# Cross-attention weighted values rebuilt query-major: a ones column for the denominators, a normalised SBUF tile, a PE transpose before the output projection, and a regrouped GpSimd order

A Trainium2 kernel in raw Bass, reviewed for correctness before it was run.

## The reference

~~~python
import numpy as np
import jax
import jax.numpy as jnp
def _softmax(x, axis=-1):
    return jax.nn.softmax(x, axis=axis)
def _gelu(x):
    return jax.nn.gelu(x, approximate=True)
def _silu(x):
    return jax.nn.silu(x)
def _sigmoid(x):
    return jax.nn.sigmoid(x)
def _layernorm(x, axis=-1, eps=1e-05):
    m = jnp.mean(x, axis=axis, keepdims=True)
    v = jnp.var(x, axis=axis, keepdims=True)
    return (x - m) / jnp.sqrt(v + eps)
def _scatter_add(tgt, idx, src, axis=0):
    return tgt.at[idx].add(src)
def _segment_sum(src, seg, n):
    return jax.ops.segment_sum(src, seg, n)
kernel_name = 'mk_xattn_seq_d2_seqx_r8_e36e69'
def setup_inputs(seed: int=0):
    np.random.seed(seed)
    _w = jnp.asarray
    def _rec_inputs():
        import jax
        import jax.numpy as jnp
        _rk = jax.random.key(seed)
        x = -0.0002928 + 1 * jax.random.normal(jax.random.fold_in(_rk, 1), (64, 128, 128), jnp.float32)
        _lenS = 128 - jax.random.randint(jax.random.fold_in(_rk, 7), (64,), 0, max(1, 128 // 4) + 1, jnp.int32)
        _lenS2 = 77 - jax.random.randint(jax.random.fold_in(_rk, 8), (64,), 0, max(1, 77 // 4) + 1, jnp.int32)
        _ctx_1024P = jax.random.normal(jax.random.fold_in(_rk, 11), (64, 16, 128), jnp.float32)
        _ctx_1024c = jax.random.dirichlet(jax.random.fold_in(_rk, 511), 0.3 * jnp.ones((16,), jnp.float32), (64, 77))
        _ctx_1024t = jnp.einsum('bsk,bkd->bsd', _ctx_1024c, _ctx_1024P)
        _ctx_1024t = _ctx_1024t * jax.lax.rsqrt(jnp.mean(jnp.square(_ctx_1024t)) + 1e-12) * 0.953939
        ctx_1024 = -1.39393e-06 + 0.999914 * (_ctx_1024t + 0.3 * jax.random.normal(jax.random.fold_in(_rk, 611), (64, 77, 128), jnp.float32))
        _validS = jnp.arange(128)[None, :] < _lenS[:, None]
        _validS2 = jnp.arange(77)[None, :] < _lenS2[:, None]
        _causal = jnp.tril(jnp.ones((128, 128), dtype=bool))
        mask_Bx1xSxS2_fk0 = jnp.where(jnp.broadcast_to(_validS2[:, None, None, :], (64, 1, 128, 77)), 0.0, 1.0).astype(jnp.float32)
        return (x, ctx_1024, mask_Bx1xSxS2_fk0)
    x, ctx_1024, mask_Bx1xSxS2_fk0 = _rec_inputs()
    def _L0_xattn_setup():
        import jax, jax.numpy as jnp
        import numpy as np
        ALPHA = 0.5
        SCORES_CLAMP = 50.0
        LN_EPS = 1e-05
        N_HEADS = 16
        key = jax.random.key(seed)
        ks = jax.random.split(key, 16)
        B, Q, K, D = (2, 256, 256, 128)
        s = 1.0 / np.sqrt(D)
        return {'query': jax.random.normal(ks[0], (B, Q, D), jnp.float32), 'key_in': jax.random.normal(ks[1], (B, K, D), jnp.float32), 'mask': jax.random.randint(ks[2], (B, 1, Q, K), 0, 2).astype(jnp.float32), 'Wq': jax.random.normal(ks[3], (D, D), jnp.float32) * s, 'bq': jnp.zeros((D,), jnp.float32), 'Wk': jax.random.normal(ks[4], (D, D), jnp.float32) * s, 'bk': jnp.zeros((D,), jnp.float32), 'Wv': jax.random.normal(ks[5], (D, D), jnp.float32) * s, 'bv': jnp.zeros((D,), jnp.float32), 'Wo': jax.random.normal(ks[6], (D, D), jnp.float32) * s, 'bo': jnp.zeros((D,), jnp.float32), 'gamma': jnp.ones((D,), jnp.float32), 'beta': jnp.zeros((D,), jnp.float32)}
    _L0_xattn_all = _L0_xattn_setup()
    _L0_xattn_in = {k: v for k, v in _L0_xattn_all.items() if k in ('Wq', 'bq', 'Wk', 'bk', 'Wv', 'bv', 'Wo', 'bo', 'gamma', 'beta')}
    del _L0_xattn_all
    def _L1_xattn_setup():
        import jax, jax.numpy as jnp
        import numpy as np
        B, N, DIM = (2, 256, 128)
        HEADS, DH = (16, 64)
        SEG = 64
        NPM = 16
        NM = 16
        DFF = int(DIM * 4 * 2 / 3)
        EPS = 1.1920929e-07
        def rms_norm(x, w):
            return x * jax.lax.rsqrt(jnp.mean(x * x, axis=-1, keepdims=True) + EPS) * w
        key = jax.random.key(seed)
        ks = jax.random.split(key, 10)
        p = lambda i, shape: jax.random.normal(ks[i], shape, jnp.float32) * 0.02
        return {'x': jax.random.normal(ks[0], (B, N, DIM), jnp.float32), 'mem_out': jax.random.normal(ks[1], (B, N, DIM), jnp.float32), 'attn_norm_w': jnp.ones((DIM,), jnp.float32), 'to_qkv_w': p(2, (DIM, 3 * HEADS * DH)), 'to_out_w': p(3, (HEADS * DH, DIM)), 'persist_mem': jax.random.normal(ks[4], (HEADS, NPM, DH), jnp.float32), 'mem_pool_norm_w': jnp.ones((DIM,), jnp.float32), 'to_mem_tokens_w': p(5, (DIM, DIM)), 'ff_norm_w': jnp.ones((DIM,), jnp.float32), 'ff_w1': p(6, (DIM, 2 * DFF)), 'ff_b1': jnp.zeros((2 * DFF,), jnp.float32), 'ff_w2': p(7, (DFF, DIM)), 'ff_b2': jnp.zeros((DIM,), jnp.float32)}
    _L1_xattn_all = _L1_xattn_setup()
    _L1_xattn_in = {k: v for k, v in _L1_xattn_all.items() if k in ('attn_norm_w', 'to_qkv_w', 'to_out_w', 'persist_mem', 'mem_pool_norm_w', 'to_mem_tokens_w', 'ff_norm_w', 'ff_w1', 'ff_b1', 'ff_w2', 'ff_b2')}
    del _L1_xattn_all
    return {'x': x, 'ctx_1024': ctx_1024, 'mask_Bx1xSxS2_fk0': mask_Bx1xSxS2_fk0, 'L0_xattn_Wq': _L0_xattn_in['Wq'], 'L0_xattn_bq': _L0_xattn_in['bq'], 'L0_xattn_Wk': _L0_xattn_in['Wk'], 'L0_xattn_bk': _L0_xattn_in['bk'], 'L0_xattn_Wv': _L0_xattn_in['Wv'], 'L0_xattn_bv': _L0_xattn_in['bv'], 'L0_xattn_Wo': _L0_xattn_in['Wo'], 'L0_xattn_bo': _L0_xattn_in['bo'], 'L0_xattn_gamma': _L0_xattn_in['gamma'], 'L0_xattn_beta': _L0_xattn_in['beta'], 'L1_xattn_attn_norm_w': _L1_xattn_in['attn_norm_w'], 'L1_xattn_to_qkv_w': _L1_xattn_in['to_qkv_w'], 'L1_xattn_to_out_w': _L1_xattn_in['to_out_w'], 'L1_xattn_persist_mem': _L1_xattn_in['persist_mem'], 'L1_xattn_mem_pool_norm_w': _L1_xattn_in['mem_pool_norm_w'], 'L1_xattn_to_mem_tokens_w': _L1_xattn_in['to_mem_tokens_w'], 'L1_xattn_ff_norm_w': _L1_xattn_in['ff_norm_w'], 'L1_xattn_ff_w1': _L1_xattn_in['ff_w1'], 'L1_xattn_ff_b1': _L1_xattn_in['ff_b1'], 'L1_xattn_ff_w2': _L1_xattn_in['ff_w2'], 'L1_xattn_ff_b2': _L1_xattn_in['ff_b2']}
def reference(x, ctx_1024, mask_Bx1xSxS2_fk0, L0_xattn_Wq, L0_xattn_bq, L0_xattn_Wk, L0_xattn_bk, L0_xattn_Wv, L0_xattn_bv, L0_xattn_Wo, L0_xattn_bo, L0_xattn_gamma, L0_xattn_beta, L1_xattn_attn_norm_w, L1_xattn_to_qkv_w, L1_xattn_to_out_w, L1_xattn_persist_mem, L1_xattn_mem_pool_norm_w, L1_xattn_to_mem_tokens_w, L1_xattn_ff_norm_w, L1_xattn_ff_w1, L1_xattn_ff_b1, L1_xattn_ff_w2, L1_xattn_ff_b2):
    import jax
    import jax.numpy as jnp
    def _L0_xattn_ref(query, key_in, mask, Wq, bq, Wk, bk, Wv, bv, Wo, bo, gamma, beta):
        import jax, jax.numpy as jnp
        import numpy as np
        ALPHA = 0.5
        SCORES_CLAMP = 50.0
        LN_EPS = 1e-05
        N_HEADS = 16
        B, Qlen, D = query.shape
        Klen = key_in.shape[1]
        H = N_HEADS
        hd = D // H
        q = (query @ Wq + bq).reshape(B, Qlen, H, hd).transpose(0, 2, 1, 3)
        k = (key_in @ Wk + bk).reshape(B, Klen, H, hd).transpose(0, 2, 1, 3)
        v = (key_in @ Wv + bv).reshape(B, Klen, H, hd).transpose(0, 2, 1, 3)
        scores = jnp.einsum('bhqd,bhkd->bhqk', q, k) / jnp.sqrt(jnp.float32(hd))
        scores = ALPHA * (scores * mask) + (1.0 - ALPHA) * scores
        scores = jnp.clip(scores, -SCORES_CLAMP, SCORES_CLAMP)
        attn = jax.nn.softmax(scores, axis=-1)
        context = jnp.einsum('bhqk,bhkd->bhqd', attn, v)
        context = context.transpose(0, 2, 1, 3).reshape(B, Qlen, D)
        out = context @ Wo + bo
        resid = query + out
        mu = jnp.mean(resid, axis=-1, keepdims=True)
        var = jnp.mean(jnp.square(resid - mu), axis=-1, keepdims=True)
        return (resid - mu) * jax.lax.rsqrt(var + LN_EPS) * gamma + beta
    def _L1_xattn_ref(x, mem_out, attn_norm_w, to_qkv_w, to_out_w, persist_mem, mem_pool_norm_w, to_mem_tokens_w, ff_norm_w, ff_w1, ff_b1, ff_w2, ff_b2):
        import jax, jax.numpy as jnp
        import numpy as np
        B, N, DIM = (2, 256, 128)
        HEADS, DH = (16, 64)
        SEG = 64
        NPM = 16
        NM = 16
        DFF = int(DIM * 4 * 2 / 3)
        EPS = 1.1920929e-07
        def rms_norm(x, w):
            return x * jax.lax.rsqrt(jnp.mean(x * x, axis=-1, keepdims=True) + EPS) * w
        b, n, _ = x.shape
        split_heads = lambda t: t.reshape(b, -1, HEADS, DH).transpose(0, 2, 1, 3)
        pooled = rms_norm(mem_out.mean(axis=1), mem_pool_norm_w)
        mem_tok = jnp.broadcast_to((pooled @ to_mem_tokens_w)[:, None, :], (b, NM, DIM))
        _, k_c, v_c = jnp.split(mem_tok @ to_qkv_w, 3, axis=-1)
        k_extra, v_extra = (split_heads(k_c), split_heads(v_c))
        xn = rms_norm(x, attn_norm_w)
        q, k, v = jnp.split(xn @ to_qkv_w, 3, axis=-1)
        q, k, v = (split_heads(q), split_heads(k), split_heads(v))
        pos = jnp.arange(n)
        inv = 1.0 / 10000.0 ** (jnp.arange(0, DH, 2, dtype=jnp.float32) / DH)
        ang = jnp.repeat(pos[:, None].astype(jnp.float32) * inv[None, :], 2, axis=-1)
        cos, sin = (jnp.cos(ang), jnp.sin(ang))
        def rope(t):
            z = t.reshape(t.shape[:-1] + (-1, 2))
            rh = jnp.stack([-z[..., 1], z[..., 0]], axis=-1).reshape(t.shape)
            return t * cos + rh * sin
        q, k = (rope(q), rope(k))
        pm = jnp.broadcast_to(persist_mem[None], (b, HEADS, NPM, DH))
        kf = jnp.concatenate([k_extra, pm, k], axis=2)
        vf = jnp.concatenate([v_extra, pm, v], axis=2)
        P = NPM + NM
        ki = jnp.arange(kf.shape[2])[None, :]
        qi = pos[:, None]
        causal = qi >= ki - P
        seg = qi // SEG == (ki - P) // SEG
        mask = causal & seg | (ki < P)
        scores = jnp.einsum('bhid,bhjd->bhij', q, kf) * DH ** (-0.5)
        scores = jnp.where(mask[None, None], scores, -1e+30)
        probs = jax.nn.softmax(scores, axis=-1)
        o = jnp.einsum('bhij,bhjd->bhid', probs, vf)
        attn_out = o.transpose(0, 2, 1, 3).reshape(b, n, HEADS * DH) @ to_out_w
        x = x + attn_out
        h = rms_norm(x, ff_norm_w) @ ff_w1 + ff_b1
        a, g = jnp.split(h, 2, axis=-1)
        x = x + jax.nn.silu(g) * a @ ff_w2 + ff_b2
        return x
    x = _L0_xattn_ref(x, ctx_1024, mask_Bx1xSxS2_fk0, L0_xattn_Wq, L0_xattn_bq, L0_xattn_Wk, L0_xattn_bk, L0_xattn_Wv, L0_xattn_bv, L0_xattn_Wo, L0_xattn_bo, L0_xattn_gamma, L0_xattn_beta)
    x = _L1_xattn_ref(x, ctx_1024, L1_xattn_attn_norm_w, L1_xattn_to_qkv_w, L1_xattn_to_out_w, L1_xattn_persist_mem, L1_xattn_mem_pool_norm_w, L1_xattn_to_mem_tokens_w, L1_xattn_ff_norm_w, L1_xattn_ff_w1, L1_xattn_ff_b1, L1_xattn_ff_w2, L1_xattn_ff_b2)
    return x
_drawn_inputs = setup_inputs
def setup_inputs(seed=0):
    import zlib
    import numpy as np
    out = dict(_drawn_inputs(seed))
    spreads = {'L0_xattn_bq': (0.0, 0.567),
     'L0_xattn_bk': (0.0, 0.8),
     'L0_xattn_bv': (0.0, 0.1),
     'L0_xattn_bo': (0.0, 0.1),
     'L0_xattn_gamma': (1.0, 0.2),
     'L0_xattn_beta': (0.0, 0.1),
     'L1_xattn_attn_norm_w': (1.0, 0.6),
     'L1_xattn_mem_pool_norm_w': (1.0, 0.6),
     'L1_xattn_ff_norm_w': (1.0, 0.6),
     'L1_xattn_ff_b1': (0.0, 0.8),
     'L1_xattn_ff_b2': (0.0, 0.1)}
    factors = {'L1_xattn_to_mem_tokens_w': 6.439, 'L1_xattn_ff_w1': 4.857, 'L1_xattn_ff_w2': 4.791}
    for name, (base, spread) in spreads.items():
        noise = np.random.default_rng([zlib.crc32(name.encode()), seed]).standard_normal(out[name].shape)
        drawn = base * np.exp(spread * noise) if base else spread * noise
        out[name] = jnp.asarray(drawn.astype(out[name].dtype))
    for name, factor in factors.items():
        out[name] = (out[name] * factor).astype(out[name].dtype)
    return out
~~~

## The kernel before

This version passed the check below.

Parts that the change does not touch are left out, as marked.

~~~python
from contextlib import ExitStack
from functools import partial
import numpy as np
import concourse.bass as bass
from concourse import mybir
ALU = mybir.AluOpType
ACT = mybir.ActivationFunctionType
F32 = mybir.dt.float32
BF16 = mybir.dt.bfloat16
F32R = mybir.dt.float32r
AX_X = mybir.AxisListType.X
B, S, D = 64, 128, 128
S2 = 77
H = 16
HD0 = D // H
GROUP = 4
DH = 64
INNER = H * DH
PAIRS = H // 2
SEG = 64
NSEG = S // SEG
NPM, NM = 16, 16
PRE = 1 + NPM
VROW = HD0 * GROUP + HD0
KEYS = SEG + PRE
VW = DH + 1
DFF = 341
FCH = 3
FROWS = [128, 128, DFF - 256]
LN_EPS, RMS_EPS = 1e-5, 1.1920929e-07
CLAMP = 50.0
BANK = 512
NEG = -1e30
CHUNKS = 4
QK = ("q0", "k0", "q1", "k1")
def banks(ctx, nc, psum, stage, first_bank, n_banks, tasks, same_bank=()):
# ... lines 37 to 39 left out
    fills = [ctx.enter_context(nc.semaphore(f"{stage}_bank{first_bank + n}_filled")) for n in range(n_banks)]
# ... lines 41 to 64 left out
def passed(eng, signal):
    eng.sem_inc(signal, 1)
def first(seq):
    return isinstance(seq, int) and seq == 0
def build(nc, seq_pack, mask_t, ctx_in, cross_pack, cols_pack, rows_pack, to_qkv_w, to_out_w, persist_mem, to_mem_tokens_w, ff_w1, ff_w2,
          c_rope, c_tables, c_select, out):
    with ExitStack() as ctx:
        def sb(name, shape, dt=F32):
            return ctx.enter_context(nc.sbuf_tensor(name, shape, dt))
        def sem(name):
            return ctx.enter_context(nc.semaphore(name))
        psum = ctx.enter_context(nc.psum_tensor("psum", [128, 8, BANK], F32))
        memv_dram = nc.dram_tensor("memv_dram", (B, INNER), F32, kind="Internal").ap()
# ... lines 78 to 86 left out
        BQ, BK, BV, NW, PW, FW = range(6)
# ... lines 88 to 96 left out
        shift_b = sb("shift_b", [128, S], BF16)
        seq_in = sb("seq_in", [128, S + S2 + D])
        xT, ctxT, x_sb = seq_in[:, 0:S], seq_in[:, S:S + S2], seq_in[:, S + S2:]
        maskT = sb("maskT", [S2, S])
        wT = sb("wT", [S2, S])
        xb = sb("xb", [S, D])
        q0T = sb("q0T", [D, S])
        k0T = sb("k0T", [D, S2])
        kmask = sb("kmask", [D, GROUP, S2])
        v0 = sb("v0", [S2, GROUP, GROUP * VROW])
        ones0 = sb("ones0", [S2, GROUP * VROW])
        z0 = sb("z0", [S2, H, S])
        rden0 = sb("rden0", [128, S])
        c0T = sb("c0T", [D, S])
        r0 = sb("r0", [S, D])
        t0g = sb("t0g", [S, D])
        y = sb("y", [S, D])
        ysq = sb("ysq", [S, D])
        xn = sb("xn", [S, D])
        st0 = sb("st0", [S, 16])
        bn0 = sb("bn0", [S, 6])
        y_keep = sb("y_keep", [S, D])
# ... lines 119 to 142 left out
        HALF = (S2 + 1) // 2
# ... lines 144 to 170 left out
        inputs_in = sem("inputs_in")
        wT_ready = sem("wT_ready")
        xb_ready = sem("xb_ready")
        k0_ready = sem("k0_ready")
        qkv0_ready = sem("qkv0_ready")
        kmask_ready = sem("kmask_ready")
        z_ready = sem("z_ready")
        clip_ready = sem("clip_ready")
        exp0_ready = sem("exp0_ready")
        c0T_ready = sem("c0T_ready")
        var0_ready, rstd0_ready = sem("var0_ready"), sem("rstd0_ready")
        ms0_ready, rms0_ready = sem("ms0_ready"), sem("rms0_ready")
        ms1_ready, rms1_ready = sem("ms1_ready"), sem("rms1_ready")
        centred_ready = sem("centred_ready")
        r_ready = sem("r_ready")
        xn_ready = sem("xn_ready")
        cross_step = sem("cross_step")
        ykeep_ready = sem("ykeep_ready")
        xnT_lo_ready = sem("xnT_lo_ready")
# ... lines 190 to 208 left out
        x1b_ready = sem("x1b_ready")
        gate_ready = sem("gate_ready")
        sT_ready = sem("sT_ready")
        tanh_step = sem("tanh_step")
        silu_ready = sem("silu_ready")
        out_ready = sem("out_ready")
        out_stored = sem("out_stored")
        cross_at, cross_fill, cross_filled, cross_free = banks(ctx, nc, psum, "cross", 0, 2, [
            ("qkv", qkv0_ready, 1, 1), *[(f"score{t}", z_ready, t + 1, 4) for t in range(4)],
            ("pv", c0T_ready, 1, 1), ("wo", r_ready, 1, 1)])
        self_at, self_fill, self_filled, self_free = banks(ctx, nc, psum, "self", 2, 4, [
            ("xnT", xnT_lo_ready, 1, 1), ("q0", rope_ready, 1, 4), ("k0", rope_ready, 2, 4), ("v0", v_ready, 1, 2),
            ("q1", rope_ready, 3, 4), ("k1", rope_ready, 4, 4),
            *[(f"{name}T", q_ready if name[0] == "q" else k_ready, int(name[1]) + 1, 2) for name in QK],
            ("v1", v_ready, 2, 2),
            *[(f"max{t}", max_ready, t + 1, 4) for t in range(4)],
            *[(f"score{t}", probs_ready, t + 1, 4) for t in range(4)],
            *[(f"pv{t}", o_ready, t + 1, 4) for t in range(4)]])
        ff_at, ff_fill, ff_filled, ff_free = banks(ctx, nc, psum, "ff", 6, 2, [
# ... lines 228 to 240 left out
        CROSS_WEIGHTS_IN, WEIGHTS_IN = 16 * len(cross_loads), 16 * len(weight_loads)
# ... lines 242 to 256 left out
        def _(sp):
            for dst, src in cross_loads:
                sp.dma_start(dst, src).then_inc(cross_w_in, 16)
            def rest_of_setup():
# ... lines 261 to 267 left out
                for dst, src in weight_loads:
                    sp.dma_start(dst, src).then_inc(w_in, 16)
                sp.wait_ge(zeros_set, 3)
                for s in range(NSEG):
                    sp.dma_start(vall[s][SEG + 1:KEYS, 0:H * VW].rearrange("n (h w) -> n h w", h=H)[:, :, 0:DH],
# ... lines 273 to 277 left out
            def body(c, a, f):
                if c is not None:
                    if not first(c):
                        wait(sp, cross_filled("qkv", c - 1))
                        passed(sp, sp_passed)
                    wait(sp, (xb_ready, c))
# ... lines 284 to 298 left out
                                     memv_dram[bass.ds(a, 1), :].rearrange("b (h d) -> b h d", h=H)).then_inc(memv_in, 16)
                if f is not None and not first(f):
                    store(f - 1)
            pipeline(sp, body, rest_of_setup)
            store(B - 1)
            sp.wait_ge(out_stored, 16 * B)
        @block.gpsimd
        def _(pool):
            nc.gpsimd.memset(nhalf[:], -0.5).then_inc(nhalf_set, 1)
            for t in (v0, ones0, *vall, half_gate, tanh_gate):
                nc.gpsimd.memset(t[:], 0.0).then_inc(zeros_step, 1)
            pool.wait_ge(zeros_step, 6)
            nc.gpsimd.memset(ones0[:].rearrange("k (r w) -> k r w", r=GROUP)[:, :, 0:HD0], 1.0).then_inc(zeros_set, 1)
            for s in range(NSEG):
                nc.gpsimd.memset(vall[s][:, 0:H * VW].rearrange("n (h w) -> n h w", h=H)[:, :, DH:VW], 1.0).then_inc(zeros_step, 1)
            pool.wait_ge(zeros_step, 8)
            for s in range(NSEG):
                mem_col = vall[s][SEG:SEG + 1, 0:H * VW].rearrange("n (h w) -> n h w", h=H)[:, :, DH:VW]
                nc.gpsimd.memset(mem_col, float(NM)).then_inc(zeros_set, 1)
            pool.wait_ge(setup_dve, 1)
            def body(c, a, f):
                def rotated(name):
                    pool.wait_ge(rope_ready, a * 4 + (QK.index(name) + 1))
                    sl = columns(name)
                    nc.gpsimd.tensor_tensor(ra[:, sl], ra[:, sl], rb[:, sl], ALU.add).then_inc(rot_ready, 1)
                def clamped(t):
                    lim = CLAMP * float(HD0) ** 0.5
                    zt = z0[:, 4 * t:4 * t + 4, :]
                    pool.wait_ge(z_ready, c * 4 + (t + 1))
                    passed(pool, pool_passed)
                    nc.gpsimd.tensor_scalar(zt, zt, lim, -lim, ALU.min, ALU.max).then_inc(clip_ready, 1)
                if c is not None:
                    pool.wait_ge(k0_ready, c + 1)
                    nc.gpsimd.tensor_tensor(kmask[:], headmask.unsqueeze(2).broadcast_to([D, GROUP, S2]),
                                            k0T[:].unsqueeze(1).broadcast_to([D, GROUP, S2]), ALU.mult).then_inc(kmask_ready, 1)
                if f is not None:
                    pool.wait_ge(ms1_ready, f + 1)
                    nc.gpsimd.tensor_tensor(st1[:, 2:3], st1[:, 0:1], nhalf[:], ALU.pow).then_inc(rms1_ready, 1)
                if a is not None:
                    if first(a):
                        pool.wait_ge(setup_dve, 4)
                        nc.gpsimd.tensor_tensor(pool_st[:, 1:2], pool_st[:, 0:1], nhalf[0:B, :], ALU.pow).then_inc(setup_pool, 1)
                    rotated("q0")
                    rotated("k0")
                if c is not None:
                    clamped(0)
                    clamped(1)
                if a is not None:
                    rotated("q1")
                    rotated("k1")
                if c is not None:
                    clamped(2)
                    clamped(3)
                if a is not None:
                    if first(a):
                        pool.wait_ge(setup_act, 3)
                    else:
                        wait(pool, self_filled("score3", a - 1))
                    mk = memk[:, bass.ds(a, 1), :].rearrange("p b c -> p c b").unsqueeze(2).broadcast_to([128, PAIRS, NSEG, 1])
                    nc.gpsimd.tensor_copy(kall[:, :, :, SEG:SEG + 1], mk).then_inc(memk_ready, 1)
                if f is not None:
                    pool.wait_ge(gate_ready, f + 1)
                    wait(pool, (sT_ready, f))
                    nc.gpsimd.tensor_tensor(ug[:], tanh_gate[:], half_gate[:], ALU.mult).then_inc(tanh_step, 1)
                    pool.wait_ge(tanh_step, f + 1)
                    nc.gpsimd.tensor_tensor(ug[:], ug[:], half_gate[:], ALU.add).then_inc(silu_ready, 1)
                if c is not None:
                    pool.wait_ge(inputs_in, c * 32 + 32)
                    wait(pool, (xn_ready, c))
                    nc.gpsimd.tensor_tensor(xb[:], x_sb[:], bo_rep[:], ALU.add).then_inc(xb_ready, 1)
                    if first(c):
                        pool.wait_ge(wqkv_hi_ready, 1)
                        nc.gpsimd.tensor_tensor(wqkv_lo[:], wqkv[:], wqkv_hi[:].bitcast(F32), ALU.subtract).then_inc(wqkv_lo_ready, 1)
                if a is not None:
                    pool.wait_ge(xn_ready, a + 1)
                    wait(pool, (x1_ready, a))
                    passed(pool, pool_passed)
                    nc.gpsimd.tensor_scalar(y_keep[:], y[:], 1.0, 0.0, ALU.mult, ALU.add).then_inc(ykeep_ready, 1)
                if f is not None:
                    pool.wait_ge(x1_ready, f + 1)
                    wait(pool, (out_ready, f))
                    nc.gpsimd.tensor_tensor(x1b[:], x1[:], b2_rep[:], ALU.add).then_inc(x1b_ready, 1)
                if c is not None:
                    pool.wait_ge(var0_ready, c + 1)
                    nc.gpsimd.tensor_tensor(st0[:, 3:4], st0[:, 2:3], nhalf[:], ALU.pow).then_inc(rstd0_ready, 1)
                    pool.wait_ge(ms0_ready, c + 1)
                    nc.gpsimd.tensor_tensor(st0[:, 6:7], st0[:, 4:5], nhalf[:], ALU.pow).then_inc(rms0_ready, 1)
            pipeline(pool, body)
        @block.scalar
        def _(act):
            copy = lambda out, in_, **k: nc.scalar.activation(out, in_, ACT.Copy, **k)
            bank = lambda n: psum[:, n, :]
            act.wait_ge(nhalf_set, 1)
            nc.scalar.activation(table_in[:], nhalf[0:1, :], ACT.Exp)
            act.wait_ge(cross_w_in, CROSS_WEIGHTS_IN)
# ... lines 394 to 399 left out
            def memory_tokens():
                act.wait_ge(setup_pe, 3)
                copy(pool_nT[:], bank(6)[:, 0:B], scale=cols[:, PW:PW + 1]).then_inc(setup_act, 1)
                act.wait_ge(setup_pe, 4)
                copy(memT[:], bank(7)[:, 0:B]).then_inc(setup_act, 1)
                act.wait_ge(setup_pe, 5)
                copy(memk[:].rearrange("p b c -> p c b"), bank(6).rearrange("p (c b) -> p c b", c=PAIRS))
                copy(memv[:, 0:BANK], bank(7)[0:B, :], scale=float(NM)).then_inc(setup_act, 1)
                act.wait_ge(setup_pe, 6)
                copy(memv[:, BANK:2 * BANK], bank(6)[0:B, :], scale=float(NM))
                pk = bank(7)[:, 0:PAIRS * NPM].rearrange("p (c n) -> p c n", c=PAIRS)
                for s in range(NSEG):
                    last = copy(kall[:, :, s, SEG + 1:KEYS], pk)
                last.then_inc(setup_act, 1)
            def body(c, a, f):
                def values(t):
                    wait(act, self_filled(f"v{t}", a))
                    for s in range(NSEG):
                        dst = vall[s][0:SEG, VW * 8 * t:VW * 8 * (t + 1)].rearrange("n (h w) -> n h w", h=8)[:, :, 0:DH]
                        last = copy(dst, self_at(f"v{t}")[SEG * s:SEG * (s + 1), :].rearrange("n (h d) -> n h d", h=8))
                    last.then_inc(v_ready, 1)
                def turned(t):
                    wait(act, self_filled(f"q{t}T", a))
                    copy(qT[:, 4 * t:4 * t + 4, :].rearrange("p c i -> p (c i)"), self_at(f"q{t}T")).then_inc(q_ready, 1)
                def heads(t):
                    wait(act, ff_filled(f"oT{t}", f))
                    copy(oT[:, 4 * t:4 * t + 4, :].rearrange("p c s -> p (c s)"), ff_at(f"oT{t}")).then_inc(oT_ready, 1)
                def exp_cross(t):
                    act.wait_ge(clip_ready, c * 4 + (t + 1))
                    zt = z0[:, 4 * t:4 * t + 4, :]
                    nc.scalar.activation(zt, zt, ACT.Exp, scale=float(HD0) ** -0.5).then_inc(exp0_ready, 1)
                if a is not None:
                    wait(act, self_filled("xnT", a))
                    copy(xnT_hi[:], self_at("xnT")[:, 0:S], scale=cols[:, NW:NW + 1]).then_inc(xnT_hi_ready, 1)
                if f is not None:
                    heads(0)
                    heads(1)
                if c is not None:
                    wait(act, cross_filled("qkv", c))
                    p = cross_at("qkv")
                    wait(act, (kmask_ready, c))
                    nc.scalar.activation(k0T[:], p[:, S:S + S2], ACT.Identity, bias=cols[:, BK:BK + 1]).then_inc(k0_ready, 1)
                    nc.scalar.activation(q0T[:], p[:, 0:S], ACT.Identity, bias=cols[:, BQ:BQ + 1])
                    copy(v0[:].rearrange("k g (r w) -> k g r w", r=GROUP)[:, :, :, 0:HD0],
                         p[0:S2, 256:384].rearrange("k (g r d) -> k g r d", g=GROUP, r=GROUP)).then_inc(qkv0_ready, 1)
                if f is not None:
                    wait(act, ff_filled("hnT", f))
                    copy(hnT[:], ff_at("hnT")[:, 0:S], scale=cols[:, FW:FW + 1]).then_inc(hnT_ready, 1)
                if c is not None:
                    act.wait_ge(inputs_in, c * 32 + 32)
                    wait(act, (z_ready, c * 4))
                    copy(wT[:], maskT[:], scale=0.5, bias=0.5).then_inc(wT_ready, 1)
                if c is not None and first(c):
                    act.wait_ge(wqkv_in, 16)
                    copy(wqkv_hi[:], wqkv[:]).then_inc(wqkv_hi_ready, 1)
                if a is not None:
                    if first(a):
                        memory_tokens()
                    values(0)
                if f is not None:
                    wait(act, ff_filled("gate", f))
                    for n in range(FCH):
                        m = FROWS[n]
                        for dst, function in ((tanh_gate, ACT.Tanh), (half_gate, ACT.Identity)):
                            last = nc.scalar.activation(dst[0:m, n, :], ff_at("gate")[0:m, S * n:S * (n + 1)], function,
                                                        scale=0.5, bias=half_bg[0:m, n:n + 1])
                    last.then_inc(gate_ready, 1)
                if a is not None:
                    turned(0)
                if c is not None:
                    exp_cross(0)
                    for t in range(1, 4):
                        exp_cross(t)
                if a is not None:
                    turned(1)
                    values(1)
                    act.wait_ge(shift_filled, a + 1)
                    copy(shift_b[0:2 * H, :], shift_at[0:2 * H, :]).then_inc(shift_ready, 1)
                    for t in range(4):
                        wait(act, self_filled(f"score{t}", a))
                        nc.scalar.activation(probs[:, 4 * t:4 * t + 4, :].rearrange("k n i -> k (n i)"),
                                             self_at(f"score{t}")[0:KEYS, :], ACT.Exp, scale=float(DH) ** -0.5).then_inc(probs_ready, 1)
            pipeline(act, body, rest_of_setup)
        @block.vector
        def _(dve):
            V = nc.vector
            def then(ins, steps_of, name, seq):
                semaphore, done = steps_of
                ins.then_inc(semaphore, 1)
# ... lines 489 to 491 left out
            V.tensor_tensor(bo_rep[:], psum[:, 2, 256:256 + D], bo_rep[:], ALU.add).then_inc(setup_dve, 1)
            dve.wait_ge(zeros_set, 3)
            V.memset(ctx_all[B:2 * B, S2 - HALF:HALF, :], 0.0).then_inc(ctx_sums_step, 1)
            dve.wait_ge(ctx_sums_step, 1)
            def sum_tokens(k):
# ... lines 497 to 505 left out
            def context_means():
                dve.wait_ge(setup_pe, 2)
                V.tensor_scalar(pool_n[:, 0, :], psum[0:B, 7, 0:D], 1.0 / S2, None, ALU.mult).then_inc(setup_dve, 1)
                dve.wait_ge(setup_dve, 3)
                V.tensor_tensor_reduce(out=pool_n[:, 1, :], in0=pool_n[:, 0, :], in1=pool_n[:, 0, :], scale=1.0 / D, scalar=RMS_EPS,
                                       op0=ALU.mult, op1=ALU.add, accum_out=pool_st[:, 0:1]).then_inc(setup_dve, 1)
            def normalised_means():
                dve.wait_ge(setup_pool, 1)
                V.tensor_scalar(pool_n[:, 2, :], pool_n[:, 0, :], pool_st[:, 1:2], None, ALU.mult).then_inc(setup_dve, 1)
            def cast_tables():
                V.tensor_copy(ident_b[:], ident[:])
# ... lines 517 to 519 left out
            def body(c, a, f):
                def rotary(name):
# ... lines 522 to 525 left out
                                    rope[:, 0, :].unsqueeze(1).broadcast_to([S, 8, DH]), ALU.mult)
                    p = self_at(name).rearrange("n (h e t) -> n h e t", h=8, t=2)[:, :, :, ::-1]
                    V.tensor_tensor(rb[:, sl].rearrange("n (h e t) -> n h e t", h=8, t=2), p,
                                    rope[:, 1, :].rearrange("n (e t) -> n e t", t=2).unsqueeze(1).broadcast_to([S, 8, DH // 2, 2]),
                                    ALU.mult).then_inc(rope_ready, 1)
                def masked(t):
                    wait(dve, cross_filled(f"score{t}", c))
                    V.tensor_tensor(z0[:, 4 * t:4 * t + 4, :], cross_at(f"score{t}")[0:S2, :].rearrange("k (h q) -> k h q", h=4),
                                    wT[:].unsqueeze(1).broadcast_to([S2, 4, S]), ALU.mult).then_inc(z_ready, 1)
                def context_sums():
                    wait(dve, cross_filled("pv", c))
                    V.reciprocal(rden0[:], cross_at("pv")[:, S:2 * S]).then_inc(cross_step, 1)
                def context():
                    wait(dve, (cross_step, cross_steps[1]("rden0", c)))
                    V.tensor_tensor(c0T[:], cross_at("pv")[:, 0:S], rden0[:], ALU.mult).then_inc(c0T_ready, 1)
                def normalised(t):
                    wait(dve, self_filled(f"pv{t}", a))
                    p = self_at(f"pv{t}")[:, 0:4 * VW].rearrange("n (h w) -> n h w", h=4)
                    then(V.reciprocal(rden1[:, 4 * t:4 * t + 4].unsqueeze(2), p[:, :, DH:VW]), self_steps, f"rden{t}", a)
                    V.tensor_tensor(o[:].rearrange("i (f n h) d -> i f h n d", f=2, h=2)[:, t // 2, t % 2, :, :], p[:, :, 0:DH],
                                    rden1[:, 4 * t:4 * t + 4].unsqueeze(2).broadcast_to([S, 4, DH]), ALU.mult).then_inc(o_ready, 1)
                if a is not None:
                    dve.wait_ge(xnT_hi_ready, a + 1)
                    V.scalar_tensor_tensor(out=xnT_lo[:], in0=self_at("xnT")[:, 0:S], scalar=cols[:, NW:NW + 1],
                                           in1=xnT_hi[:].bitcast(F32), op0=ALU.mult, op1=ALU.subtract).then_inc(xnT_lo_ready, 1)
                    rotary("q0")
                    if first(a):
# ... lines 553 to 565 left out
                if f is not None:
                    if not first(f):
                        wait(dve, ff_filled("hnT", f - 1))
                    dve.wait_ge(rms1_ready, f + 1)
                    V.tensor_scalar(hn[:], x1[:], st1[:, 2:3], None, ALU.mult).then_inc(hn_ready, 1)
                if a is not None:
                    rotary("q1")
# ... lines 573 to 577 left out
                    for t in range(4):
                        masked(t)
                    if first(c):
                        sum_tokens(2)
                if a is not None:
                    for t in range(2):
                        wait(dve, self_filled(f"k{t}T", a))
                        V.tensor_copy(kall[:, 4 * t:4 * t + 4, :, 0:SEG],
                                      self_at(f"k{t}T").rearrange("p (c s j) -> p c s j", c=4, s=NSEG)).then_inc(k_ready, 1)
                if a is not None:
                    for t in range(4):
                        wait(dve, self_filled(f"max{t}", a))
                        V.reduce_max(mx[:, 4 * t:4 * t + 4], self_at(f"max{t}")[:, 0:4 * KEYS].rearrange("i (n k) -> i n k", n=4),
                                     AX_X).then_inc(max_ready, 1)
                    dve.wait_ge(max_ready, a * 4 + 4)
                    then(V.tensor_scalar(mt[:, 0, :], mx[:], -1.0, None, ALU.mult), self_steps, "hi", a)
                    V.scalar_tensor_tensor(out=mt[:, 1, :], in0=mx[:], scalar=-1.0, in1=mt[:, 0, :],
                                           op0=ALU.mult, op1=ALU.subtract).then_inc(mt_ready, 1)
                if c is not None:
                    context_sums()
                    context()
                if f is not None:
                    wait(dve, ff_filled("lin", f))
                    dve.wait_ge(silu_ready, f + 1)
                    for n in range(FCH):
                        m = FROWS[n]
                        last = V.scalar_tensor_tensor(out=sT[0:m, n, :], in0=ff_at("lin")[0:m, S * n:S * (n + 1)],
                                                      scalar=ff_bias[0:m, 0, n:n + 1], in1=ug[0:m, n, :], op0=ALU.add, op1=ALU.mult)
                    last.then_inc(sT_ready, 1)
                if c is not None:
                    wait(dve, cross_filled("wo", c))
                    dve.wait_ge(xb_ready, c + 1)
                    V.tensor_tensor(r0[:], cross_at("wo")[:, 0:D], xb[:], ALU.add).then_inc(r_ready, 1)
                    dve.wait_ge(r_ready, c + 1)
                    then(V.bn_stats(bn0[:], r0[:]), cross_steps, "bn", c)
                    passed(dve, dve_passed)
                    then(V.bn_aggr(st0[:, 0:2], bn0[:]), cross_steps, "mean", c)
                    V.tensor_scalar(st0[:, 2:3], st0[:, 1:2], LN_EPS, None, ALU.add).then_inc(var0_ready, 1)
                    V.scalar_tensor_tensor(out=t0g[:], in0=r0[:], scalar=st0[:, 0:1], in1=ga_rep[:],
                                           op0=ALU.subtract, op1=ALU.mult).then_inc(centred_ready, 1)
                if c is not None:
                    wait(dve, (ykeep_ready, c))
# ... lines 620 to 632 left out
                if c is not None:
                    if not first(c):
                        wait(dve, self_filled("xnT", c - 1))
                    dve.wait_ge(rms0_ready, c + 1)
                    V.tensor_scalar(xn[:], y[:], st0[:, 6:7], None, ALU.mult).then_inc(xn_ready, 1)
                if a is not None:
                    normalised(1)
# ... lines 640 to 643 left out
        def _(pe):
# ... lines 645 to 651 left out
            def context_means():
                pe.wait_ge(setup_dve, 2)
                mm(bank(7)[0:B, 0:D], stage2[:, SEG:2 * SEG], ctx_sums[:, CHUNKS, :]).then_inc(setup_pe, 1)
            def memory_tokens():
                pe.wait_ge(setup_dve, 5)
                nc.tensor.transpose(bank(6)[:, 0:B], pool_n[:, 2, :], ident[0:B, 0:B]).then_inc(setup_pe, 1)
                pe.wait_ge(setup_act, 1)
                mm(bank(7)[:, 0:B], wmem[:], pool_nT[:]).then_inc(setup_pe, 1)
                pe.wait_ge(setup_act, 2)
                for n in range(PAIRS):
                    mm(bank(6)[:, B * n:B * (n + 1)], wqkv[:, INNER + 128 * n:INNER + 128 * (n + 1)], memT[:])
                mm(bank(7)[0:B, :], memT[:], wqkv[:, 2 * INNER:2 * INNER + BANK]).then_inc(setup_pe, 1)
                pe.wait_ge(setup_act, 3)
                mm(bank(6)[0:B, :], memT[:], wqkv[:, 2 * INNER + BANK:3 * INNER])
                for n in range(PAIRS):
                    last = nc.tensor.transpose(bank(7)[:, NPM * n:NPM * (n + 1)], pm_sb[:, 128 * n:128 * (n + 1)], ident[0:NPM, 0:NPM])
                last.then_inc(setup_pe, 1)
            q_upper = qT[:].bitcast(BF16).rearrange("p c (i t) -> p c i t", t=2)[:, :, :, 1]
            k_upper = kall[:].bitcast(BF16).rearrange("p c s (k t) -> p c s k t", t=2)[:, :, :, :, 1]
            def body(c, a, f):
                def project(name):
# ... lines 673 to 676 left out
                    mm(self_at(name), xnT_hi[:], wqkv_lo[:, w], start=False, stop=False)
                    mm(self_at(name), xnT_lo[:], wqkv_hi[:, w], start=False).then_inc(self_fill(name), 1)
                def cross_scores(*groups):
                    for g in groups:
                        wait(pe, cross_free(f"score{g}", c))
                    for r in range(GROUP):
                        for g in groups:
                            rows = slice(32 * g, 32 * (g + 1))
                            last = mm(cross_at(f"score{g}")[0:S2, S * r:S * (r + 1)], kmask[rows, r, :], q0T[rows, :], start=r == 0)
                            if r == GROUP - 1:
                                last.then_inc(cross_fill(f"score{g}"), 1)
                def weigh_cross(*groups):
                    for r in range(GROUP):
                        window = slice(32 * r, 32 * (r + 1))
                        for g in groups:
                            mm(cross_at("pv")[32 * g:32 * (g + 1), 0:S], v0[:, g, window], z0[:, 4 * g + r, :], start=r == 0)
                        for g in groups:
                            last = mm(cross_at("pv")[32 * g:32 * (g + 1), S:2 * S], ones0[:, window], z0[:, 4 * g + r, :], start=False)
                    return last
                def turn(name):
                    wait(pe, self_free(f"{name}T", a))
                    pe.wait_ge(rot_ready, a * 4 + (QK.index(name) + 1))
                    lo = columns(name).start
                    for n in range(4):
                        last = nc.tensor.transpose(self_at(f"{name}T")[:, 128 * n:128 * (n + 1)],
                                                   ra[:, lo + 128 * n:lo + 128 * (n + 1)], ident[:])
                    last.then_inc(self_fill(f"{name}T"), 1)
                def maxima(half):
                    if half == 1:
# ... lines 706 to 709 left out
                    for n in range(4):
                        for h in range(2):
# ... lines 712 to 716 left out
                            if n == 3:
                                last.then_inc(self_fill(f"max{t}"), 1)
                def scores(half):
                    wait(pe, self_free(f"score{2 * half + 1}", a))
# ... lines 721 to 726 left out
                def less_maxima(t):
                    for n in range(4):
                        last = mm(self_at(f"score{t}")[0:KEYS, S * n:S * (n + 1)], select_b[:, 4 * t + n, :], shift_b[:], start=False)
                    last.then_inc(self_fill(f"score{t}"), 1)
                def weigh(t):
                    for n in range(4):
# ... lines 733 to 765 left out
                if f is not None:
                    wait(pe, ff_free("out", f))
                    for n in range(PAIRS):
                        if n % 4 == 0:
                            pe.wait_ge(oT_ready, f * 2 + (n // 4 + 1))
                        last = mm(ff_at("out")[:, 0:D], oT[:, n, :], wout[:, n, :], start=n == 0, stop=n == PAIRS - 1)
                    last.then_inc(ff_fill("out"), 1)
                if a is not None:
                    project("k0")
# ... lines 775 to 779 left out
                if f is not None:
                    wait(pe, ff_free("hnT", f))
                    pe.wait_ge(hn_ready, f + 1)
                    nc.tensor.transpose(ff_at("hnT")[:, 0:S], hn[:], ident[:]).then_inc(ff_fill("hnT"), 1)
                if c is not None:
                    pe.wait_ge(qkv0_ready, c + 1)
                    pe.wait_ge(kmask_ready, c + 1)
                    cross_scores(0, 1)
                if f is not None:
                    pe.wait_ge(hnT_ready, f + 1)
                    for name, part in (("gate", 1), ("lin", 0)):
                        wait(pe, ff_free(name, f))
                        for n in range(FCH):
                            lo = DFF * part + 128 * n
                            last = mm(ff_at(name)[0:FROWS[n], S * n:S * (n + 1)], w1[:, lo:lo + FROWS[n]], hnT[:])
                        last.then_inc(ff_fill(name), 1)
                if a is not None:
                    turn("q0")
                    turn("k0")
                if c is not None:
                    cross_scores(2, 3)
                if a is not None:
                    turn("q1")
                    project("v1")
                    turn("k1")
                if c is not None:
                    wait(pe, cross_free("pv", c))
                    pe.wait_ge(exp0_ready, c * 4 + 2)
                    weigh_cross(0, 1)
                    pe.wait_ge(exp0_ready, c * 4 + 4)
                    weigh_cross(2, 3).then_inc(cross_fill("pv"), 1)
                if a is not None:
                    if first(a):
                        pe.wait_ge(setup_act, 4)
                        pe.wait_ge(consts_cast, 1)
                    pe.wait_ge(q_ready, a * 2 + 2)
                    pe.wait_ge(k_ready, a * 2 + 2)
                    pe.wait_ge(memk_ready, a + 1)
                    maxima(0)
                    maxima(1)
                    scores(0)
                    if f is not None:
                        pe.wait_ge(gate_ready, f + 1)
                    pe.wait_ge(mt_ready, a + 1)
                    mm(shift_at[0:2 * H, :], mt[:].rearrange("i p h -> i (p h)"), ident_b[:]).then_inc(shift_filled, 1)
                    scores(1)
                    pe.wait_ge(shift_ready, a + 1)
                if c is not None:
                    pe.wait_ge(c0T_ready, c + 1)
                    mm(cross_at("wo")[:, 0:D], c0T[:], wo[:]).then_inc(cross_fill("wo"), 1)
                if a is not None:
                    for t in range(4):
                        less_maxima(t)
                if f is not None:
                    wait(pe, ff_free("down", f))
                    pe.wait_ge(sT_ready, f + 1)
                    for n in range(FCH):
                        m = FROWS[n]
                        last = mm(ff_at("down")[:, 0:D], sT[0:m, n, :], w2[0:m, n, :], start=n == 0, stop=n == FCH - 1)
                    last.then_inc(ff_fill("down"), 1)
                if a is not None:
                    if first(a):
# ... lines 842 to 853 left out
def constants():
# ... lines 855 to 862 left out
    stack = np.tile(np.eye(SEG), (2, 1)).astype(f)
    causal = np.tile(np.where(i[None, :] > i[:, None], NEG, 0.0), (2, 1)).astype(f)
    shift = np.tile(np.concatenate([np.zeros((64, SEG)), np.where(i[:, None] > i[None, :], NEG, 0.0)]), (1, NSEG)).astype(f)
# ... lines 866 to 891 left out
def kernel(**inputs):
# ... lines 893 to 896 left out
    for n, value in enumerate(layout(inputs)):
        value = np.ascontiguousarray(value)
        arrays[f"in_{n}"] = value
        args.append(nc.dram_tensor(f"in_{n}", value.shape, mybir.dt.from_np(value.dtype), kind="ExternalInput").ap())
    out = nc.dram_tensor("out", (B, S, D), F32, kind="ExternalOutput").ap()
# ... lines 902 to 904 left out
~~~

## The change

The cross-attention PV step now uses each head's exponentiated scores as the stationary operand and a nine-column value block as the moving one. One matmul per head then yields both the eight outputs and the softmax denominator with queries on partitions. VectorE takes 16 reciprocals per query and writes the normalised heads to `c0`; TensorE transposes `c0` and ScalarE evacuates it to `c0T` for the output projection. This replaces the windowed `v0`/`ones0` matmuls and the full `[128, S]` reciprocal. The new steps are placed among the self-attention steps so that the engines stay busy.

~~~diff
--- before.py
+++ after.py
@@ -20,9 +20,9 @@
 SEG = 64
 NSEG = S // SEG
 NPM, NM = 16, 16
 PRE = 1 + NPM
-VROW = HD0 * GROUP + HD0
+VROW = HD0 + 1
 KEYS = SEG + PRE
 VW = DH + 1
 DFF = 341
 FCH = 3
@@ -102,12 +102,12 @@
         xb = sb("xb", [S, D])
         q0T = sb("q0T", [D, S])
         k0T = sb("k0T", [D, S2])
         kmask = sb("kmask", [D, GROUP, S2])
-        v0 = sb("v0", [S2, GROUP, GROUP * VROW])
-        ones0 = sb("ones0", [S2, GROUP * VROW])
+        v0 = sb("v0", [S2, H, VROW])
         z0 = sb("z0", [S2, H, S])
-        rden0 = sb("rden0", [128, S])
+        rden0 = sb("rden0", [S, H])
+        c0 = sb("c0", [S, D])
         c0T = sb("c0T", [D, S])
         r0 = sb("r0", [S, D])
         t0g = sb("t0g", [S, D])
         y = sb("y", [S, D])
@@ -176,8 +176,9 @@
         kmask_ready = sem("kmask_ready")
         z_ready = sem("z_ready")
         clip_ready = sem("clip_ready")
         exp0_ready = sem("exp0_ready")
+        c0_ready = sem("c0_ready")
         c0T_ready = sem("c0T_ready")
         var0_ready, rstd0_ready = sem("var0_ready"), sem("rstd0_ready")
         ms0_ready, rms0_ready = sem("ms0_ready"), sem("rms0_ready")
         ms1_ready, rms1_ready = sem("ms1_ready"), sem("rms1_ready")
@@ -214,9 +215,9 @@
         out_ready = sem("out_ready")
         out_stored = sem("out_stored")
         cross_at, cross_fill, cross_filled, cross_free = banks(ctx, nc, psum, "cross", 0, 2, [
             ("qkv", qkv0_ready, 1, 1), *[(f"score{t}", z_ready, t + 1, 4) for t in range(4)],
-            ("pv", c0T_ready, 1, 1), ("wo", r_ready, 1, 1)])
+            ("pv", c0_ready, 1, 1), ("c0T", c0T_ready, 1, 1), ("wo", r_ready, 1, 1)])
         self_at, self_fill, self_filled, self_free = banks(ctx, nc, psum, "self", 2, 4, [
             ("xnT", xnT_lo_ready, 1, 1), ("q0", rope_ready, 1, 4), ("k0", rope_ready, 2, 4), ("v0", v_ready, 1, 2),
             ("q1", rope_ready, 3, 4), ("k1", rope_ready, 4, 4),
             *[(f"{name}T", q_ready if name[0] == "q" else k_ready, int(name[1]) + 1, 2) for name in QK],
@@ -304,15 +305,15 @@
             sp.wait_ge(out_stored, 16 * B)
         @block.gpsimd
         def _(pool):
             nc.gpsimd.memset(nhalf[:], -0.5).then_inc(nhalf_set, 1)
-            for t in (v0, ones0, *vall, half_gate, tanh_gate):
+            for t in (*vall, half_gate, tanh_gate):
                 nc.gpsimd.memset(t[:], 0.0).then_inc(zeros_step, 1)
-            pool.wait_ge(zeros_step, 6)
-            nc.gpsimd.memset(ones0[:].rearrange("k (r w) -> k r w", r=GROUP)[:, :, 0:HD0], 1.0).then_inc(zeros_set, 1)
+            nc.gpsimd.memset(v0[:], 1.0).then_inc(zeros_set, 1)
+            pool.wait_ge(zeros_step, 4)
             for s in range(NSEG):
                 nc.gpsimd.memset(vall[s][:, 0:H * VW].rearrange("n (h w) -> n h w", h=H)[:, :, DH:VW], 1.0).then_inc(zeros_step, 1)
-            pool.wait_ge(zeros_step, 8)
+            pool.wait_ge(zeros_step, 6)
             for s in range(NSEG):
                 mem_col = vall[s][SEG:SEG + 1, 0:H * VW].rearrange("n (h w) -> n h w", h=H)[:, :, DH:VW]
                 nc.gpsimd.memset(mem_col, float(NM)).then_inc(zeros_set, 1)
             pool.wait_ge(setup_dve, 1)
@@ -337,19 +338,13 @@
                 if a is not None:
                     if first(a):
                         pool.wait_ge(setup_dve, 4)
                         nc.gpsimd.tensor_tensor(pool_st[:, 1:2], pool_st[:, 0:1], nhalf[0:B, :], ALU.pow).then_inc(setup_pool, 1)
-                    rotated("q0")
-                    rotated("k0")
-                if c is not None:
-                    clamped(0)
-                    clamped(1)
-                if a is not None:
-                    rotated("q1")
-                    rotated("k1")
-                if c is not None:
-                    clamped(2)
-                    clamped(3)
+                    for name in QK:
+                        rotated(name)
+                if c is not None:
+                    for t in range(4):
+                        clamped(t)
                 if a is not None:
                     if first(a):
                         pool.wait_ge(setup_act, 3)
                     else:
@@ -439,10 +434,9 @@
                     p = cross_at("qkv")
                     wait(act, (kmask_ready, c))
                     nc.scalar.activation(k0T[:], p[:, S:S + S2], ACT.Identity, bias=cols[:, BK:BK + 1]).then_inc(k0_ready, 1)
                     nc.scalar.activation(q0T[:], p[:, 0:S], ACT.Identity, bias=cols[:, BQ:BQ + 1])
-                    copy(v0[:].rearrange("k g (r w) -> k g r w", r=GROUP)[:, :, :, 0:HD0],
-                         p[0:S2, 256:384].rearrange("k (g r d) -> k g r d", g=GROUP, r=GROUP)).then_inc(qkv0_ready, 1)
+                    copy(v0[:, :, 0:HD0], p[0:S2, 256:384].rearrange("k (h d) -> k h d", h=H)).then_inc(qkv0_ready, 1)
                 if f is not None:
                     wait(act, ff_filled("hnT", f))
                     copy(hnT[:], ff_at("hnT")[:, 0:S], scale=cols[:, FW:FW + 1]).then_inc(hnT_ready, 1)
                 if c is not None:
@@ -472,8 +466,12 @@
                         exp_cross(t)
                 if a is not None:
                     turned(1)
                     values(1)
+                if c is not None:
+                    wait(act, cross_filled("c0T", c))
+                    copy(c0T[:], cross_at("c0T")[:, 0:S]).then_inc(c0T_ready, 1)
+                if a is not None:
                     act.wait_ge(shift_filled, a + 1)
                     copy(shift_b[0:2 * H, :], shift_at[0:2 * H, :]).then_inc(shift_ready, 1)
                     for t in range(4):
                         wait(act, self_filled(f"score{t}", a))
@@ -531,14 +529,16 @@
                 def masked(t):
                     wait(dve, cross_filled(f"score{t}", c))
                     V.tensor_tensor(z0[:, 4 * t:4 * t + 4, :], cross_at(f"score{t}")[0:S2, :].rearrange("k (h q) -> k h q", h=4),
                                     wT[:].unsqueeze(1).broadcast_to([S2, 4, S]), ALU.mult).then_inc(z_ready, 1)
-                def context_sums():
+                def context():
                     wait(dve, cross_filled("pv", c))
-                    V.reciprocal(rden0[:], cross_at("pv")[:, S:2 * S]).then_inc(cross_step, 1)
-                def context():
-                    wait(dve, (cross_step, cross_steps[1]("rden0", c)))
-                    V.tensor_tensor(c0T[:], cross_at("pv")[:, 0:S], rden0[:], ALU.mult).then_inc(c0T_ready, 1)
+                    p = cross_at("pv")[:, 0:H * VROW].rearrange("n (h w) -> n h w", h=H)
+                    then(V.reciprocal(rden0[:].unsqueeze(2), p[:, :, HD0:VROW]), cross_steps, "rden0", c)
+                    if not first(c):
+                        wait(dve, cross_filled("c0T", c - 1))
+                    V.tensor_tensor(c0[:].rearrange("n (h d) -> n h d", h=H), p[:, :, 0:HD0],
+                                    rden0[:].unsqueeze(2).broadcast_to([S, H, HD0]), ALU.mult).then_inc(c0_ready, 1)
                 def normalised(t):
                     wait(dve, self_filled(f"pv{t}", a))
                     p = self_at(f"pv{t}")[:, 0:4 * VW].rearrange("n (h w) -> n h w", h=4)
                     then(V.reciprocal(rden1[:, 4 * t:4 * t + 4].unsqueeze(2), p[:, :, DH:VW]), self_steps, f"rden{t}", a)
@@ -583,8 +583,10 @@
                     for t in range(2):
                         wait(dve, self_filled(f"k{t}T", a))
                         V.tensor_copy(kall[:, 4 * t:4 * t + 4, :, 0:SEG],
                                       self_at(f"k{t}T").rearrange("p (c s j) -> p c s j", c=4, s=NSEG)).then_inc(k_ready, 1)
+                if c is not None:
+                    context()
                 if a is not None:
                     for t in range(4):
                         wait(dve, self_filled(f"max{t}", a))
                         V.reduce_max(mx[:, 4 * t:4 * t + 4], self_at(f"max{t}")[:, 0:4 * KEYS].rearrange("i (n k) -> i n k", n=4),
@@ -592,11 +594,8 @@
                     dve.wait_ge(max_ready, a * 4 + 4)
                     then(V.tensor_scalar(mt[:, 0, :], mx[:], -1.0, None, ALU.mult), self_steps, "hi", a)
                     V.scalar_tensor_tensor(out=mt[:, 1, :], in0=mx[:], scalar=-1.0, in1=mt[:, 0, :],
                                            op0=ALU.mult, op1=ALU.subtract).then_inc(mt_ready, 1)
-                if c is not None:
-                    context_sums()
-                    context()
                 if f is not None:
                     wait(dve, ff_filled("lin", f))
                     dve.wait_ge(silu_ready, f + 1)
                     for n in range(FCH):
@@ -684,15 +683,11 @@
                             rows = slice(32 * g, 32 * (g + 1))
                             last = mm(cross_at(f"score{g}")[0:S2, S * r:S * (r + 1)], kmask[rows, r, :], q0T[rows, :], start=r == 0)
                             if r == GROUP - 1:
                                 last.then_inc(cross_fill(f"score{g}"), 1)
-                def weigh_cross(*groups):
-                    for r in range(GROUP):
-                        window = slice(32 * r, 32 * (r + 1))
-                        for g in groups:
-                            mm(cross_at("pv")[32 * g:32 * (g + 1), 0:S], v0[:, g, window], z0[:, 4 * g + r, :], start=r == 0)
-                        for g in groups:
-                            last = mm(cross_at("pv")[32 * g:32 * (g + 1), S:2 * S], ones0[:, window], z0[:, 4 * g + r, :], start=False)
+                def weigh_cross(g):
+                    for h in range(GROUP * g, GROUP * (g + 1)):
+                        last = mm(cross_at("pv")[:, VROW * h:VROW * (h + 1)], z0[:, h, :], v0[:, h, :])
                     return last
                 def turn(name):
                     wait(pe, self_free(f"{name}T", a))
                     pe.wait_ge(rot_ready, a * 4 + (QK.index(name) + 1))
@@ -803,12 +798,12 @@
                     project("v1")
                     turn("k1")
                 if c is not None:
                     wait(pe, cross_free("pv", c))
-                    pe.wait_ge(exp0_ready, c * 4 + 2)
-                    weigh_cross(0, 1)
-                    pe.wait_ge(exp0_ready, c * 4 + 4)
-                    weigh_cross(2, 3).then_inc(cross_fill("pv"), 1)
+                    for g in range(4):
+                        pe.wait_ge(exp0_ready, c * 4 + (g + 1))
+                        last = weigh_cross(g)
+                    last.then_inc(cross_fill("pv"), 1)
                 if a is not None:
                     if first(a):
                         pe.wait_ge(setup_act, 4)
                         pe.wait_ge(consts_cast, 1)
@@ -816,8 +811,12 @@
                     pe.wait_ge(k_ready, a * 2 + 2)
                     pe.wait_ge(memk_ready, a + 1)
                     maxima(0)
                     maxima(1)
+                if c is not None:
+                    wait(pe, cross_free("c0T", c))
+                    nc.tensor.transpose(cross_at("c0T")[:, 0:S], c0[:], ident[:]).then_inc(cross_fill("c0T"), 1)
+                if a is not None:
                     scores(0)
                     if f is not None:
                         pe.wait_ge(gate_ready, f + 1)
                     pe.wait_ge(mt_ready, a + 1)
~~~

## The check

The check is the build for the chip, then a run in the instruction-level simulator with its race detector on. The run must end, and the outputs must be finite and agree with the reference within bounds. The ways it can end:

A. it passes
B. a data race: two accesses to the same memory (SBUF, PSUM or DRAM) that nothing orders, a PSUM bank conflict among them
C. a semaphore race: a wait that different increments can meet, or an increment or clear that is not ordered with a wait and can change what the wait sees
D. deadlock or hang: instructions wait on each other for ever, whether the build finds the cycle, the simulator stops, or the run times out
E. NaN or inf turns up in an output or on the way
F. wrong values: finite, but they differ from the reference by more than the check allows
G. a read of memory that was never written or still holds another tile's data, or an access out of bounds
H. the build refuses the kernel: no space, an operand or instruction that the hardware rules do not allow, or a check of the builder such as low-precision accumulation
I. the chip stops the program with an error

## The review, before the run

**Least trusted: `c0`, VectorE to TensorE.** `context()` writes `c0` and signals `.then_inc(c0_ready, 1)`. TensorE reads it in `nc.tensor.transpose(cross_at("c0T")[:, 0:S], c0[:], ident[:])`. The only wait added before that read is `wait(pe, cross_free("c0T", c))`.

`cross_free` waits for the previous occupant of the bank. Elsewhere, data readiness is waited for separately: the `hnT` transpose has both `ff_free("hnT", f)` and `pe.wait_ge(hn_ready, f + 1)`.

The body of `banks` is not shown. Its use, such as `scores` waiting on `score1` to cover the `max` tiles, fits round-robin placement. With two banks:
- Bank 0 holds qkv, score1, score3, c0T.
- Bank 1 holds score0, score2, pv, wo.

The occupant before `c0T` is therefore `score3`, whose drain is `z_ready >= 4c+4`. The `exp0_ready` waits already imply that value. `c0_ready` is the drain of `pv`, and only `cross_free("wo", c)` would wait on it. No such call is visible, so nothing shown waits on `c0_ready`.

**Could another wait cover it?** `context()` starts only after the `pv` fill, so only PE waits after that fill count. Apart from the two setup waits under `first(a)`, these are `q_ready`, `k_ready`, `memk_ready` and the waits inside `maxima`.
- VectorE signals `k_ready` before it calls `context()`.
- `q_ready` and `v_ready` come from ScalarE, and `memk_ready` from GpSimd. None of these depends on `c0`.
- `max_ready` does come after `context()`, but PE first meets it in `scores(0)`, after the transpose.

On trip 0, `a` is None and none of these waits exists. PE finishes the last `pv` matmul and transposes at once, while VectorE still needs a reciprocal and a multiply. The read of `c0` and the write of `c0` are unordered. On trip 0 the bytes read have never been written.

**Follow-on.** `wo` now sits in bank 1 after `pv`, and on a trip with no self-attention work PE waits only for `c0T_ready`. That would imply `pv` is drained if the transpose followed `c0_ready`. Without that link, the `wo` matmul may also overwrite bank 1 while VectorE reads `pv`.

**Second doubt: `ident` on trip 0.** The transpose makes the cross stage use `ident` in its first trip. Visible earlier uses are in later stages or in the memory setup. If `ident` is among `weight_loads` rather than `cross_loads`, this read may precede its load. The list is not shown.

**Third doubt: `v0` initialisation.** GpSimd sets `v0` to 1.0 and ScalarE overwrites columns 0:8. The wait ordering ScalarE's first copy is not shown. `zeros_set` still totals 1+2 = 3, and the visible `zeros_step` waits become 4 and 6, matching four memsets plus two.

**Found safe**
- Head layout: the old offset 32g+8r equals 8h with h = 4g+r, so `"k (h d)"` and `z0[:, h, :]` agree.
- PV shapes: `[77,128].T @ [77,9]` gives `[128,9]`; 16 × 9 = 144 columns fit one bank.
- PSUM bits: each head's matmul is its own start. The Trainium skill's PSUM page says `first_mm` clears bits and not data, so earlier heads survive.
- Reuse of `c0` next trip: `wait(dve, cross_filled("c0T", c - 1))`.
- Reuse of `c0T`, `v0`, `z0`: PE program order plus `cross_filled` covers them.
- Own-engine `rden0`: `then(..., cross_steps, "rden0", c)` keeps its place in the step count.
- Deadlock: PE runs pv, maxima, c0T, scores; VectorE runs k copies, context, maxima; ScalarE runs exp, `turned(1)`, `values(1)`, c0T, shift. No cycle.
- GpSimd regrouping: `rotated` does not depend on `clamped`.
- Numerics: fp32 throughout, with the same softmax and no new approximation.

**Kind of failure.** The missing edge is a read-write race on `c0`. Its first trip could instead show up as an uninitialised read or NaN, if that is reported before the conflicting write.

Chances: A 6%, B 66%, C 3%, D 3%, E 9%, F 2%, G 9%, H 2%, I 0%.

Forecast: B.

## The result

The version produced NaN or inf.

~~~text
NonfiniteError: psum has 16384 nan elements, 100%
~~~

## The repair

A later version passed the same check. Against the failing version:

~~~diff
--- before.py
+++ after.py
@@ -808,18 +808,19 @@
                         pe.wait_ge(setup_act, 4)
                         pe.wait_ge(consts_cast, 1)
                     pe.wait_ge(q_ready, a * 2 + 2)
                     pe.wait_ge(k_ready, a * 2 + 2)
                     pe.wait_ge(memk_ready, a + 1)
                     maxima(0)
                     maxima(1)
                 if c is not None:
                     wait(pe, cross_free("c0T", c))
+                    pe.wait_ge(c0_ready, c + 1)
                     nc.tensor.transpose(cross_at("c0T")[:, 0:S], c0[:], ident[:]).then_inc(cross_fill("c0T"), 1)
                 if a is not None:
                     scores(0)
                     if f is not None:
                         pe.wait_ge(gate_ready, f + 1)
                     pe.wait_ge(mt_ready, a + 1)
                     mm(shift_at[0:2 * H, :], mt[:].rearrange("i p h -> i (p h)"), ident_b[:]).then_inc(shift_filled, 1)
                     scores(1)
                     pe.wait_ge(shift_ready, a + 1)
~~~

## Why

**The fault.** The change adds a producer and consumer pair on the SBUF tile `c0` and orders it in one direction only. VectorE's `context()` writes `c0` and ends with `.then_inc(c0_ready, 1)`. TensorE then runs `nc.tensor.transpose(cross_at("c0T")[:, 0:S], c0[:], ident[:])`. The wait printed just before it is `wait(pe, cross_free("c0T", c))`, which by its use elsewhere waits for the PSUM bank's previous occupant and not for the data in `c0`. The reverse direction is present: `wait(dve, cross_filled("c0T", c - 1))` stops VectorE from overwriting `c0` too early.

**Order of events at the first cross-stage trip, c = 0.**
- TensorE finishes the sixteen `weigh_cross` matmuls. The last one signals `cross_fill("pv")`.
- Only now can VectorE pass `wait(dve, cross_filled("pv", c))`. It must finish the reciprocal into `rden0` before it can multiply into `c0`.
- TensorE needs nothing from that work. If no self-attention trip is active, the `a` blocks are skipped and the transpose follows at once.
- Nothing earlier in the kernel is shown writing `c0`, so it still holds the simulator's NaN fill.
- The transpose writes `[128, S]`, which is 128 × 128 = 16384 elements. That is the count in "psum has 16384 nan elements, 100%".

The `wo` product and the other `[128, 128]` transposes have the same size, so the count alone does not single out `c0T`. The repair points to the read of `c0`.

**The repair.** It is one line, `pe.wait_ge(c0_ready, c + 1)`, placed before the transpose. `c0_ready` rises by one per cross trip, so the threshold is reached only when `context()` has written `c0` for trip c. This is a cure: it supplies the missing read-after-write edge on every trip.

It also orders `wo`. If tiles go round-robin over the two cross banks, `wo` follows `pv` in one bank, and on a trip with no self-attention work the wait printed before TensorE writes it is the one for `c0T_ready`. With the new line, `c0T_ready` comes after VectorE's last read of `pv`. No line of the repair is unrelated to the fault.

The repaired version passes with the new value layout, the 1.0 fill of `v0`, the changed `zeros_step` counts, the GpSimd order and the ScalarE placement all unchanged.

**Not settled.** The message does not say whether the NaN was caught at the transpose's result or further on. In principle the added wait could also have ordered a late load of `ident`, since the load lists are left out. Nothing points to that, and the missing `c0` edge explains the message without it. Whether the race detector would have reported the pair on a later trip is not run.

## On a chip

Yes. The Trainium skill's overview of the architecture says engines run in parallel and synchronise only through semaphores, so on a chip the transpose could read leftover bytes at the first trip and the previous batch row's `c0` afterwards, giving wrong values with no error. If `wo` shares `pv`'s bank, its matmul could also, on a trip with no self-attention work, meet VectorE's read of `pv`, which the skill's PSUM page describes as a collision error; this rests on the code and those pages, and no chip run is shown.

## The review in hindsight

The review found the fault. Its deciding step was to search for any wait on `c0_ready` and to compare the new transpose with the `hnT` one, which has both a bank wait and `pe.wait_ge(hn_ready, f + 1)`. It then chose B at 66% and left E at 9%.

The step that went wrong is the last one: "Its first trip could instead show up as an uninitialised read or NaN, if that is reported before the conflicting write." The condition was left open although the review had already worked out the order that bears on it: "PE finishes the last `pv` matmul and transposes at once, while VectorE still needs a reciprocal and a multiply."

The read therefore comes first, of bytes the review itself called never written, and such bytes are NaN in the simulator. By that order the conflicting write comes later, so a symptom of the read, here NaN in a full 128 × 128 PSUM result, was likelier to come first than a race.

Nothing bears out the doubts about `ident` and the first write of `v0`: the repair changes neither and passes.

## What to carry to other kernels

When a change puts a new SBUF tile between two engines and its consumer writes PSUM, look for two things that the waits at the consumer have to cover: the free PSUM destination and the source data. A semaphore that is incremented but waited on by no path the consumer takes is a strong sign that the second is missing. To forecast the symptom, work out which side gets there first on the first trip: if the reader runs before the tile's first write, an uninitialised read or the simulator's NaN fill can be reported before any race.
